# A change to a kernel

A Trainium2 kernel in Tile for eight cores. Each change is traced through the code before it is run; then its result is given, and at the end why.

## The inputs

From the reference program:

~~~python
kernel_name = 'mk_adaln_d1_jaxref_r8_d61b3a'
_drawn_inputs = setup_float32
def setup_float32(seed: int=0):
    np.random.seed(seed)
    _w = jnp.asarray
    def _L0_attn_setup():
        import jax, jax.numpy as jnp
        import numpy as np
        INFTY_APPROX = 1e+30
        ROTARY_BASE = 10000.0
        ATTN_SCALE = 1.0 / 128.0
        def rope(x):
            T, D = (x.shape[-2], x.shape[-1])
            half = D // 2
            pos = jnp.arange(T, dtype=jnp.float32)[:, None]
            freqs = jnp.power(ROTARY_BASE, -jnp.arange(half, dtype=jnp.float32) / half)[None, :]
            rad = pos * freqs
            cos = jnp.cos(rad).astype(x.dtype)
            sin = jnp.sin(rad).astype(x.dtype)
            even, odd = jnp.split(x, 2, axis=-1)
            r_even = even * cos - odd * sin
            r_odd = even * sin + odd * cos
            return jnp.concatenate([r_even, r_odd], axis=-1)
        key = jax.random.key(0)
        ks = jax.random.split(key, 5)
        B, T, M, H, D = (2, 256, 256, 16, 128)
        stddev = M ** (-0.5)
        return {'x': jax.random.normal(ks[0], (B, T, M), dtype=jnp.float32), 'wq': stddev * jax.random.normal(ks[1], (M, H, D), dtype=jnp.float32), 'wk': stddev * jax.random.normal(ks[2], (M, H, D), dtype=jnp.float32), 'wv': stddev * jax.random.normal(ks[3], (M, H, D), dtype=jnp.float32), 'wo': stddev * jax.random.normal(ks[4], (H, D, M), dtype=jnp.float32)}
    _L0_attn_in = _L0_attn_setup()
    def _L0_ffn_setup():
        import jax, jax.numpy as jnp
        import numpy as np
        B, S, H, E, K, I = (2, 128, 256, 32, 8, 96)
        key = jax.random.key(0)
        ks = jax.random.split(key, 5)
        scaled = lambda k, shp, fan: jax.random.normal(k, shp, jnp.float32) * fan ** (-0.5)
        return {'hidden_states': jax.random.normal(ks[0], (B, S, H), jnp.float32), 'router_w': scaled(ks[1], (E, H), H), 'w_gate': scaled(ks[2], (E, H, I), H), 'w_up': scaled(ks[3], (E, H, I), H), 'w_down': scaled(ks[4], (E, I, H), I)}
    _L0_ffn_in = _L0_ffn_setup()
    _L0_c = _w((lambda *s: np.random.randn(*s).astype(np.float32) * 0.05)(4, 256))
    _L0_wmod = _w((lambda *s: np.random.randn(*s).astype(np.float32) * 0.05)(256, 6 * 256) * 256 ** (-0.5))
    _d = {'L0_attn_x': _L0_attn_in['x'], 'L0_attn_wq': _L0_attn_in['wq'], 'L0_attn_wk': _L0_attn_in['wk'], 'L0_attn_wv': _L0_attn_in['wv'], 'L0_attn_wo': _L0_attn_in['wo'], 'L0_ffn_router_w': _L0_ffn_in['router_w'], 'L0_ffn_w_gate': _L0_ffn_in['w_gate'], 'L0_ffn_w_up': _L0_ffn_in['w_up'], 'L0_ffn_w_down': _L0_ffn_in['w_down'], 'L0_c': _L0_c, 'L0_wmod': _L0_wmod}
    _x0 = _d['L0_attn_x']
    _d['L0_attn_x'] = jax.random.normal(jax.random.fold_in(jax.random.key(0), 1), (4, 512, 256), dtype=_x0.dtype)
    del _x0
    return _d
def setup_float32(seed=0):
    import zlib
    import numpy as np
    out = dict(_drawn_inputs(seed))
    spreads = {}
    factors = {'L0_attn_wq': 7.871, 'L0_attn_wk': 7.798}
    for name, (base, spread) in spreads.items():
        noise = np.random.default_rng([zlib.crc32(name.encode()), seed]).standard_normal(out[name].shape)
        drawn = base * np.exp(spread * noise) if base else spread * noise
        out[name] = jnp.asarray(drawn.astype(out[name].dtype))
    for name, factor in factors.items():
        out[name] = (out[name] * factor).astype(out[name].dtype)
    return out
def setup_inputs():
    return {k: jnp.asarray(v).astype(jnp.bfloat16) for k, v in setup_float32(0).items()}
~~~

## The kernel

This version passes the check below.

~~~python
import numpy as np
import ml_dtypes
import concourse.bass as bass
import concourse.tile as tile
from concourse import mybir
from concourse.libnrt import (
    PhysicalAddress,
    get_dma_mask_from_physical,
    logical_to_physical_core_id,
)
BF = mybir.dt.bfloat16
F32 = mybir.dt.float32
AF = mybir.ActivationFunctionType
OP = mybir.AluOpType
ENG = mybir.EngineType
T, M, D, HL = 512, 256, 128, 8
E, I = 32, 96
NT = E * I // 128
def input_shard_spec():
    ab = ("core_a", "core_b")
    return {
        "L0_attn_x": (ab, None, None),
        "L0_attn_wq": (None, "hbm", None),
        "L0_attn_wk": (None, "hbm", None),
        "L0_attn_wv": (None, "hbm", None),
        "L0_attn_wo": ("hbm", None, None),
        "L0_c": (ab, None),
    }
def rope_tables():
    half = D // 2
    pos = np.arange(T, dtype=np.float32)[None, :]
    fr = np.power(np.float32(10000.0), -np.arange(half, dtype=np.float32) / half)[:, None]
    rad = pos * fr
    c, s = np.cos(rad), np.sin(rad)
    return np.concatenate([c, c], 0), np.concatenate([-s, s], 0)
def peer(arm, rank):
    lg = arm.logical - arm.logical % 8 + rank
    ph = logical_to_physical_core_id(lg, arm.node_id_4, trn_type="TRN2")
    return ph, PhysicalAddress.from_phys(ph)
def pick(mask, taken, n):
    free = mask & ~taken
    bits = [e for e in range(16) if free >> e & 1][:n]
    assert len(bits) == n, (hex(mask), hex(taken))
    return sum(1 << e for e in bits)
def kernel(tc, ins, outs):
    nc = tc.nc
    out = outs[0]
    x, wq, wk, wv = (ins["L0_attn_" + k] for k in ("x", "wq", "wk", "wv"))
    wo = ins["L0_attn_wo"]
    c, wmod, rw = ins["L0_c"], ins["L0_wmod"], ins["L0_ffn_router_w"]
    wg, wu, wd = (ins["L0_ffn_w_" + k] for k in ("gate", "up", "down"))
    cos_np, sin_np = rope_tables()
    cs_dram = nc.inline_tensor(np.stack([cos_np, sin_np], 1).astype(ml_dtypes.bfloat16), "rope_cs")
    id_dram = nc.inline_tensor(np.eye(128).astype(ml_dtypes.bfloat16), "ident_bf")
    wdr_t = [nc.dram_tensor(f"w_bounce{g}", [E, 128], BF) for g in range(2)]
    with (
        tc.sbuf_pool(name="const", bufs=1) as cp,
        tc.sbuf_pool(name="work", bufs=2) as wp,
        tc.sbuf_pool(name="deep", bufs=4) as dp,
        tc.psum_pool(name="ps", bufs=1) as pp,
    ):
        def bank(name, dtype=F32):
            n = 2 if name in ("a", "s", "o") else 1
            return pp.tile([128, 512 if dtype == F32 else 1024], dtype, name=name, bufs=n)
        x_sb = cp.tile([128, 4, M], BF, name="x_sb")
        c_sb = cp.tile([128, 2], BF, name="c_sb")
        wm_sb = cp.tile([128, 2, 6 * M], BF, name="wm_sb")
        ident = cp.tile([128, 128], BF, name="ident")
        wqk_sb = cp.tile([128, 2, 2, HL * D], BF, name="wqk_sb")
        wv_sb = cp.tile([128, 2, HL * D], BF, name="wv_sb")
        cs_sb = cp.tile([128, 2, T], BF, name="cs_sb")
        wo_sb = cp.tile([128, HL, M], BF, name="wo_sb")
        xo_sb = cp.tile([128, 2, M], BF, name="xo_sb")
        rw_sb = cp.tile([32, M], BF, name="rw_sb")
        wg_sb = cp.tile([128, 2, E * I], BF, name="wg_sb")
        wu_sb = cp.tile([128, 2, E * I], BF, name="wu_sb")
        wd_sb = cp.tile([128, NT, M], BF, name="wd_sb")
        xr = x[0, :, :].rearrange("(t p) m -> p t m", p=128)
        wmr = wmod[:, :].rearrange("(k p) n -> p k n", p=128)
        wqr = [w[:, :, :].rearrange("(k p) h d -> p k (h d)", p=128) for w in (wq, wk)]
        wvr = wv[:, :, :].rearrange("(k p) h d -> p k (h d)", p=128)
        wdr = wd[:, :, :].rearrange("e i m -> (e i) m").rearrange("(t p) m -> p t m", p=128)
        def load_wqk(h0, h1):
            for i in range(2):
                nc.sync.dma_start(wqk_sb[:, i, :, h0 * D:h1 * D], wqr[i][:, :, h0 * D:h1 * D])
        def load_expert_in(*pieces):
            for piece in pieces:
                g, which, k = piece // 4, piece // 2 % 2, piece % 2
                w, w_sb = ((wg, wg_sb), (wu, wu_sb))[which]
                nc.sync.dma_start(
                    w_sb[:, k, :].rearrange("p (e i) -> p e i", e=E)[:, g * 8:(g + 1) * 8, :],
                    w[g * 8:(g + 1) * 8, k * 128:(k + 1) * 128, :].rearrange("e p i -> p e i"),
                )
        def late_loads(h):
            if h == 0:
                load_wqk(4, 6)
            elif h == 1:
                load_wqk(6, 8)
                nc.sync.dma_start(wo_sb[:], wo[:, :, :].rearrange("h d m -> d h m"))
            elif h == 2:
                hbm = nc.sync.partition_id() % 2
                for g in range(2):
                    nc.sync.dma_start(xo_sb[:, g, :], x[0, bass.ds(hbm * 128 + g * 256, 128), :])
                nc.sync.dma_start(rw_sb[:], rw[:, :])
                load_expert_in(0)
            elif h < 5:
                load_expert_in(h - 2)
            elif h < 7:
                load_expert_in(2 * h - 7, 2 * h - 6)
            else:
                load_expert_in(*range(7, 12))
        with tc.manual_schedule(engines={ENG.PE, ENG.Activation, ENG.DVE, ENG.Pool, ENG.SP}):
            nc.scalar.preload_act_table_set("natural_log_exp_and_others")
            nc.sync.dma_start(x_sb[:, 0:2, :], xr[:, 0:2, :])
            nc.sync.dma_start(x_sb[:, 2:4, :], xr[:, 2:4, :])
            nc.sync.dma_start(c_sb[:], c[0, :].rearrange("(k p) -> p k", p=128))
            nc.sync.dma_start(wm_sb[:, :, 0:512], wmr[:, :, 0:512])
            nc.sync.dma_start(ident[:], id_dram[:, :])
            load_wqk(0, 2)
            nc.sync.dma_start(cs_sb[:], cs_dram[:, :, :])
            nc.sync.dma_start(wv_sb[:, :, 0:512], wvr[:, :, 0:512])
            load_wqk(2, 4)
            nc.sync.dma_start(wm_sb[:, :, 512:], wmr[:, :, 512:])
            nc.sync.dma_start(wv_sb[:, :, 512:], wvr[:, :, 512:])
            ones = cp.tile([128, 512], BF, name="ones")
            zeros = cp.tile([128, 128], BF, name="zeros")
            eps = cp.tile([128, 1], F32, name="eps")
            v_sb = cp.tile([128, 4, HL, 132], BF, name="v_sb")
            nc.vector.memset(zeros[:], 0.0)
            nc.vector.memset(ones[:], 1.0)
            nc.vector.memset(eps[:], 1e-5)
            og, og2 = [cp.tile([128, 2, M], BF, name=n) for n in ("og", "og2")]
            gout, gout2 = [cp.tile([128, 2, 8, M], BF, name=n) for n in ("gout", "gout2")]
            part, part2 = [cp.tile([128, 4, M], BF, name=n) for n in ("part", "part2")]
            flags = cp.tile([128, 8, 16], BF, name="flags")
            nc.gpsimd.memset(v_sb[:, :, :, 128:129], 1.0)
            nc.gpsimd.memset(gout[:], 0.0)
            nc.gpsimd.memset(gout2[:], 0.0)
            nc.gpsimd.memset(flags[:], 0.0)
            hv = nc.vector.partition_id() % 2
            with tc.collective(replica_groups=[list(range(8))], shared_outs=[og[:], gout[:], og2[:], gout2[:], flags[:]], sems=9) as cc:
                wacc = [bank("w0"), bank("w1")]
                def clear_wacc(stop):
                    for w in wacc:
                        nc.tensor.matmul(w[:], zeros[:], ones[:], start=True, stop=stop)
                for i in range(5):
                    clear_wacc(i < 4)
                def norm_scale(mv, rs):
                    nc.scalar.activation(rs, mv, AF.Ln, bias=eps[:])
                    nc.scalar.activation(rs, rs, AF.Exp, scale=-0.5)
                sc = cp.tile([128, 2], BF, name="sc")
                ce = cp.tile([128, 2], F32, name="ce")
                st1 = cp.tile([128, 4, 6], F32, name="st1")
                mv1 = cp.tile([128, 4, 2], F32, name="mv1")
                rs1 = cp.tile([128, 4], F32, name="rs1")
                xn = cp.tile([128, 4, M], BF, name="xn")
                modT = cp.tile([128, 8], F32, name="modT")
                hT = cp.tile([128, 2, T], BF, name="hT")
                nc.scalar.activation(ce[:], c_sb[:], AF.Exp, scale=-1.0)
                for g in range(2):
                    gs = slice(2 * g, 2 * g + 2)
                    for t in (2 * g, 2 * g + 1):
                        nc.vector.bn_stats(st1[:, t, :], x_sb[:, t, :])
                        if t == 2:
                            nc.vector.tensor_scalar_add(ce[:], ce[:], 1.0)
                    if g:
                        nc.vector.reciprocal(ce[:], ce[:])
                    for t in (2 * g, 2 * g + 1):
                        nc.vector.bn_aggr(mv1[:, t, :], st1[:, t, :])
                    norm_scale(mv1[:, gs, 1], rs1[:, gs])
                nc.vector.tensor_mul(sc[:], c_sb[:], ce[:])
                mps = bank("a")
                tps = [bank("s", BF) for k in range(2)]
                def keep_warm(n):
                    ps = bank("o")
                    for i in range(n):
                        nc.tensor.matmul(ps[:, 0:512], zeros[:], ones[:], start=True, stop=True)
                for g in range(2):
                    for t in (2 * g, 2 * g + 1):
                        nc.vector.tensor_scalar(xn[:, t, :], x_sb[:, t, :], mv1[:, t, 0:1], rs1[:, t:t + 1],
                                                OP.subtract, OP.mult)
                        for k in range(2):
                            nc.tensor.transpose(tps[k][:, t * 128:(t + 1) * 128],
                                                xn[:, t, k * 128:(k + 1) * 128], ident[:])
                    if g == 0:
                        for j, ch in enumerate((0, 1, 2, 3)):
                            for k in range(2):
                                nc.tensor.matmul(mps[:, j:j + 1], wm_sb[:, k, ch * 128:(ch + 1) * 128],
                                                 sc[:, k:k + 1], start=(k == 0), stop=(k == 1))
                    keep_warm(1 if g == 0 else 4)
                nc.vector.tensor_copy(modT[:, 0:2], mps[:, 0:2])
                nc.vector.tensor_scalar_add(modT[:, 2:4], mps[:, 2:4], 1.0)
                nc.vector.tensor_scalar(hT[:, 0, :], tps[0][:, 0:T], modT[:, 2:3], modT[:, 0:1],
                                        OP.mult, OP.add)
                nc.scalar.activation(hT[:, 1, :], tps[1][:, 0:T], AF.Identity, scale=modT[:, 3:4],
                                     bias=modT[:, 1:2])
                gab = cp.tile([128, 2, M], BF, name="gab")
                rwT = cp.tile([128, 2, E], BF, name="rwT")
                def second_modulation():
                    gps = bank("a")
                    gc = cp.tile([128, 4], F32, name="gc")
                    gs = cp.tile([128, 4], F32, name="gs")
                    dg = cp.tile([128, 4, 128], BF, name="dg")
                    for j, ch in enumerate((4, 5, 10, 11)):
                        for k in range(2):
                            nc.tensor.matmul(gps[:, j:j + 1], wm_sb[:, k, ch * 128:(ch + 1) * 128],
                                             sc[:, k:k + 1], start=(k == 0), stop=(k == 1))
                    nc.vector.tensor_copy(gc[:], gps[:, 0:4])
                    nc.vector.tensor_scalar(gs[:], gc[:], 0.0, 2.0, OP.is_ge, OP.mult)
                    nc.vector.tensor_scalar_sub(gs[:], gs[:], 1.0)
                    nc.vector.tensor_mul(gc[:], gs[:], gc[:])
                    nc.vector.scalar_tensor_tensor(gc[:], gc[:], 0.25, gs[:], OP.max, OP.mult)
                    for j in range(4):
                        nc.vector.tensor_scalar_mul(dg[:, j, :], ident[:], gc[:, j:j + 1])
                    return dg
                def spread_gates(dg):
                    gps2 = bank("a")
                    nc.tensor.matmul(gps2[:], ones[:, 0:128], dg[:].rearrange("p j n -> p (j n)"),
                                     start=True, stop=True)
                    nc.scalar.copy(gab[:].rearrange("p a m -> p (a m)"), gps2[:])
                def router_setup():
                    mps2 = bank("a")
                    for j, ch in enumerate((6, 7, 8, 9)):
                        for k in range(2):
                            nc.tensor.matmul(mps2[:, j:j + 1], wm_sb[:, k, ch * 128:(ch + 1) * 128],
                                             sc[:, k:k + 1], start=(k == 0), stop=(k == 1))
                    nc.vector.tensor_copy(modT[:, 4:6], mps2[:, 0:2])
                    nc.vector.tensor_scalar_add(modT[:, 6:8], mps2[:, 2:4], 1.0)
                    rps = bank("a", BF)
                    for k in range(2):
                        nc.tensor.transpose(rps[:, k * E:(k + 1) * E], rw_sb[:, k * 128:(k + 1) * 128],
                                            ident[0:32, 0:32])
                    nc.vector.tensor_copy(rwT[:].rearrange("p k e -> p (k e)"), rps[:, 0:2 * E])
                qkt, qst = {}, {}
                def proj(h, i, slot=None):
                    slot = h if slot is None else slot
                    if i == 0:
                        qkt[slot] = wp.tile([128, 2, T], BF, name="qk", bufs=3)
                    ps = bank("a")
                    for k in range(2):
                        nc.tensor.matmul(ps[:], wqk_sb[:, i, k, bass.ds(h * 128, 128)], hT[:, k, :],
                                         start=(k == 0), stop=(k == 1))
                    nc.scalar.copy(qkt[slot][:, i, :], ps[:])
                    if i == 1:
                        qs = qst[slot] = wp.tile([128, 2, T], BF, name="qs", bufs=3)
                        nc.sync.dma_start(qs[0:64, :, :], qkt[slot][64:128, :, :])
                        nc.sync.dma_start(qs[64:128, :, :], qkt[slot][0:64, :, :])
                def rope(h, whole=False):
                    qk, qs = qkt.pop(h), qst.pop(h)
                    qr = wp.tile([128, 2, T], BF, name="qr", bufs=8)
                    t2 = wp.tile([128, 2, T], BF, name="t2")
                    cb, sb = (cs_sb[:, i, :].unsqueeze(1).to_broadcast([128, 2, T]) for i in range(2))
                    nc.vector.tensor_mul(qr[:], qk[:], cb)
                    nc.vector.tensor_mul(t2[:], qs[:], sb)
                    if whole:
                        nc.vector.tensor_add(qr[:], qr[:], t2[:])
                    else:
                        nc.vector.tensor_add(qr[:, 1, :], qr[:, 1, :], t2[:, 1, :])
                    return qr, t2
                def rope_end(qr, t2):
                    nc.gpsimd.tensor_add(qr[:, 0, :], qr[:, 0, :], t2[:, 0, :])
                def values(n, ts):
                    for t in ts:
                        ps = bank("s")
                        for k in range(2):
                            nc.tensor.matmul(ps[:], hT[:, k, t * 128:(t + 1) * 128],
                                             wv_sb[:, k, n * 512:(n + 1) * 512],
                                             start=(k == 0), stop=(k == 1))
                        dst = v_sb[:, t, n * 4:(n + 1) * 4, 0:128]
                        src = ps[:].rearrange("p (h d) -> p h d", h=4)
                        if t % 2 and n == 0:
                            nc.vector.tensor_copy(dst, src)
                        else:
                            nc.scalar.copy(dst, src)
                pts, ons, oTs, qrs = {}, {}, {}, {}
                def score(h, part):
                    g = part > 0
                    if part < 2:
                        pts[h, g] = wp.tile([128, 1024 if g else 512], BF, name=f"pT{int(g)}", bufs=3)
                    pT, s = pts[h, g], bank("s")
                    q, k = qrs[h][0][:, 0, :], qrs[h][0][:, 1, :]
                    for i, (j, t0, t1) in enumerate((((0, 0, 2), (1, 1, 2)), ((0, 2, 4), (1, 2, 4)),
                                                     ((2, 2, 4), (3, 3, 4)))[part]):
                        n = (t1 - t0) * 128
                        nc.tensor.matmul(s[:, i * 256:i * 256 + n], k[:, j * 128:(j + 1) * 128],
                                         q[:, t0 * 128:t1 * 128], start=True, stop=True)
                    n, o = (512 if part == 1 else 384), (512 if part == 2 else 0)
                    nc.scalar.activation(pT[:, o:o + n], s[:, 0:n], AF.Exp, scale=1.0 / 128)
                    if part != 1:
                        a = pT[:, o:o + 512].rearrange("p (a b) -> p a b", a=2)[:, :, 0:128]
                        nc.gpsimd.affine_select(a, a, [[0, 2], [1, 128]], OP.is_ge, 0.0, base=0,
                                                channel_multiplier=-1)
                rall = cp.tile([128, HL, 4], F32, name="rall")
                def attend(h, g):
                    pT = pts.pop((h, g))
                    on = ons[h, g] = wp.tile([128, 2, D], BF, name="on", bufs=5)
                    ps = bank("o")
                    for t in range(2):
                        for j in range(2 * g + t + 1):
                            b = j * 256 + (t - (j % 2 if j // 2 == g else 0)) * 128
                            nc.tensor.matmul(ps[:, t * 129:(t + 1) * 129], pT[:, b:b + 128],
                                             v_sb[:, j, h, 0:129], start=(j == 0), stop=(j == 2 * g + t))
                    v = ps[:, 0:258].rearrange("p (t c) -> p t c", c=129)
                    r = rall[:, h, 2 * g:2 * g + 2]
                    nc.vector.reciprocal(r, v[:, :, 128])
                    nc.vector.tensor_mul(on[:], v[:, :, 0:D], r.unsqueeze(2).to_broadcast([128, 2, D]))
                def flip(copy, *halves):
                    ps = bank("a", BF)
                    oT = wp.tile([128, T], BF, name="oT", bufs=4)
                    for i, hg in enumerate(halves):
                        on = ons.pop(hg)
                        for t in range(2):
                            nc.tensor.transpose(ps[:, (2 * i + t) * 128:(2 * i + t + 1) * 128], on[:, t, :], ident[:])
                        oTs[hg] = oT[:, i * 256:(i + 1) * 256]
                    n = 256 * len(halves)
                    copy(oT[:, 0:n], ps[:, 0:n])
                left = [HL, HL]
                def project_out(h, g):
                    oT = oTs.pop((h, g))
                    left[g] -= 1
                    for t in range(2):
                        nc.tensor.matmul(wacc[g][:, t * M:(t + 1) * M], oT[:, t * 128:(t + 1) * 128],
                                         wo_sb[:, h, :], start=False, stop=(left[g] == 0 and t == 1))
                def drain(copy, g, part):
                    copy(part[:, 2 * g:2 * g + 2, :].rearrange("p t m -> p (t m)"), wacc[g][:])
                def scale_wo(n):
                    ws = wo_sb[:, 2 * n:2 * n + 2, :]
                    nc.gpsimd.tensor_mul(ws, ws, gab[:, 0, :].unsqueeze(1).to_broadcast([128, 2, M]))
                LO, HI = 1e-25, 1e25
                cnt16 = cp.tile([128, 16], BF, name="cnt16")
                def sums_in_range():
                    gd = cp.tile([128, HL * 4], F32, name="gd")
                    cnt = cp.tile([128, 1], F32, name="cnt")
                    rv = rall[:].rearrange("p h t -> p (h t)")
                    nc.vector.tensor_scalar(gd[:], rv, LO, None, OP.is_gt)
                    nc.vector.scalar_tensor_tensor(gd[:], rv, HI, gd[:], OP.is_lt, OP.mult, accum_out=cnt[:])
                    nc.vector.tensor_copy(cnt16[:], cnt[:].to_broadcast([128, 16]))
                def load_count():
                    cnt = cp.tile([128, 1], F32, name="cntall")
                    cnb = cp.tile([128, 1], BF, name="cntallb")
                    cnti = cp.tile([1, 1], mybir.dt.int32, name="cnti")
                    nc.vector.reduce_sum(cnt[:], flags[:, :, 0], mybir.AxisListType.X)
                    nc.vector.tensor_copy(cnb[:], cnt[:])
                    ps = bank("s")
                    nc.tensor.matmul(ps[0:1, 0:1], cnb[:], ones[:, 0:1], start=True, stop=True)
                    nc.vector.tensor_copy(cnti[:], ps[0:1, 0:1])
                    return nc.values_load(cnti[0:1, 0:1], min_val=0, max_val=128 * HL * 32)
                def exact_attention():
                    neg = cp.tile([128, 128], BF, name="neg")
                    nc.gpsimd.memset(neg[:], 0.0)
                    nc.gpsimd.affine_select(neg[:], neg[:], [[-1, 128]], OP.is_ge, -1.28e32, base=0,
                                            channel_multiplier=1)
                    wacc[:] = [bank("w0"), bank("w1")]
                    clear_wacc(False)
                    vf = v_sb[:].rearrange("p j h c -> p j (h c)")
                    wf = wo_sb[:].rearrange("p h m -> p (h m)")
                    with tc.For_i(0, HL, 1) as h:
                        for i in range(2):
                            proj(h, i, -1)
                        qr, t2 = rope(-1)
                        rope_end(qr, t2)
                        ob = bank("o")
                        for t in range(4):
                            n = (t + 1) * 128
                            s = bank("s")
                            nc.tensor.matmul(s[:, 0:n], qr[:, 0, t * 128:n], qr[:, 1, 0:n], start=True, stop=False)
                            nc.tensor.matmul(s[:, t * 128:n], ident[:], neg[:], start=False, stop=True)
                            mx = wp.tile([128, 3], F32, name="mx")
                            p = wp.tile([128, T], BF, name="px")
                            nc.vector.reduce_max(mx[:, 0:1], s[:, 0:n], mybir.AxisListType.X)
                            nc.vector.tensor_scalar_mul(mx[:, 0:1], mx[:, 0:1], -1.0 / 128)
                            nc.scalar.activation(p[:, 0:n], s[:, 0:n], AF.Exp, scale=1.0 / 128,
                                                 bias=mx[:, 0:1], accum_out=mx[:, 1:2])
                            nc.vector.reciprocal(mx[:, 2:3], mx[:, 1:2])
                            nc.vector.tensor_scalar_mul(p[:, 0:n], p[:, 0:n], mx[:, 2:3])
                            ft = bank("a", BF)
                            for j in range(t + 1):
                                nc.tensor.transpose(ft[:, j * 128:(j + 1) * 128], p[:, j * 128:(j + 1) * 128],
                                                    ident[:])
                            pf = wp.tile([128, T], BF, name="pf")
                            nc.scalar.copy(pf[:, 0:n], ft[:, 0:n])
                            for j in range(t + 1):
                                nc.tensor.matmul(ob[:, t * 128:n], vf[:, j, bass.ds(h * 132, D)],
                                                 pf[:, j * 128:(j + 1) * 128], start=(j == 0), stop=(j == t))
                        oT = wp.tile([128, T], BF, name="oT", bufs=4)
                        nc.scalar.copy(oT[:], ob[:])
                        for t in range(4):
                            nc.tensor.matmul(wacc[t // 2][:, (t % 2) * M:(t % 2 + 1) * M],
                                             oT[:, t * 128:(t + 1) * 128], wf[:, bass.ds(h * M, M)],
                                             start=False, stop=False)
                    for w in wacc:
                        nc.tensor.matmul(w[:], zeros[:], ones[:], start=False, stop=True)
                def send_part(g, part, og, sem):
                    for arm in tc.SwitchCoreId([ENG.Pool], n=512):
                        r = arm.logical % 8
                        ph, pa = peer(arm, r ^ 1)
                        m = pick(get_dma_mask_from_physical(arm.pa.phys, ph), 0, 16)
                        cc.remote_dma_fused([bass.RemoteDMATransfer(
                            dma_engine_mask=m,
                            srcs=[part[:, 2 * g + (r ^ 1) % 2, :]],
                            dsts=[bass.Dst(og[:, g, :], rid=pa.rid, pnc=pa.pnc, write_sem=sem.sem)],
                            alu_op=bass.HOSTGEN_ALU_COPY)])
                x1 = cp.tile([128, 2, M], F32, name="x1")
                xn2 = cp.tile([128, 2, M], BF, name="xn2")
                h2T = cp.tile([128, 2, 256], BF, name="h2T")
                st2 = cp.tile([128, 2, 6], F32, name="st2")
                mv2 = cp.tile([128, 2, 2], F32, name="mv2")
                rs2 = cp.tile([128, 2], F32, name="rs2")
                mhalf = cp.tile([128, 1], F32, name="mhalf")
                nc.gpsimd.memset(mhalf[:], -0.5)
                def own_part(g, part):
                    nc.vector.tensor_add(x1[:, g, :], xo_sb[:, g, :],
                                         part[:, bass.ds(hv + 2 * g, 1), :].rearrange("p o m -> p (o m)"))
                def second_norm(g, og):
                    nc.vector.tensor_add(x1[:, g, :], x1[:, g, :], og[:, g, :])
                    nc.vector.bn_stats(st2[:, g, :], x1[:, g, :])
                    nc.vector.bn_aggr(mv2[:, g, :], st2[:, g, :])
                    nc.gpsimd.tensor_scalar_add(rs2[:, g:g + 1], mv2[:, g, 1:2], 1e-5)
                    nc.gpsimd.tensor_tensor(rs2[:, g:g + 1], rs2[:, g:g + 1], mhalf[:], OP.pow)
                    nc.vector.tensor_scalar(xn2[:, g, :], x1[:, g, :], mv2[:, g, 0:1], rs2[:, g:g + 1],
                                            OP.subtract, OP.mult)
                def second_hT(g):
                    tp = bank("a", BF)
                    for k in range(2):
                        nc.tensor.transpose(tp[:, k * 128:(k + 1) * 128], xn2[:, g, k * 128:(k + 1) * 128], ident[:])
                    ns = slice(g * 128, (g + 1) * 128)
                    for k in range(2):
                        nc.vector.tensor_scalar(h2T[:, k, ns], tp[:, k * 128:(k + 1) * 128], modT[:, 6 + k:7 + k],
                                                modT[:, 4 + k:5 + k], OP.mult, OP.add)
                lg = cp.tile([128, 2, E], F32, name="lg")
                m8 = cp.tile([128, 2, 8], F32, name="m8")
                ngm = cp.tile([128, 2], F32, name="ngm")
                ex = cp.tile([128, 2, E], F32, name="ex")
                mr = cp.tile([128, 2, E], F32, name="mr")
                sm = cp.tile([128, 2], F32, name="sm")
                wgt = cp.tile([128, 2, E], BF, name="wgt")
                wT = cp.tile([32, 2, 128], BF, name="wT")
                wbc = [cp.tile([128, 3, 8, 128], BF, name=f"wbc{g}") for g in range(2)]
                def route(t):
                    lps = bank("a")
                    for k in range(2):
                        nc.tensor.matmul(lps[:, 0:E], h2T[:, k, t * 128:(t + 1) * 128],
                                         rwT[:, k, :], start=(k == 0), stop=(k == 1))
                    nc.vector.tensor_copy(lg[:, t, :], lps[:, 0:E])
                    nc.vector.max(m8[:, t, :], lg[:, t, :])
                    nc.vector.tensor_scalar_mul(ngm[:, t:t + 1], m8[:, t, 0:1], -1.0)
                    nc.scalar.activation(ex[:, t, :], lg[:, t, :], AF.Exp, bias=ngm[:, t:t + 1])
                    nc.vector.match_replace(mr[:, t, :], m8[:, t, :], lg[:, t, :], -3e38)
                    nc.vector.scalar_tensor_tensor(ex[:, t, :], mr[:, t, :], -2.9e38, ex[:, t, :], OP.is_lt,
                                                   OP.mult, accum_out=sm[:, t:t + 1])
                    nc.vector.reciprocal(sm[:, t:t + 1], sm[:, t:t + 1])
                    nc.vector.tensor_scalar_mul(wgt[:, t, :].rearrange("p (z g) -> p g z", z=4),
                                                ex[:, t, :].rearrange("p (g z) -> p g z", z=4), sm[:, t:t + 1])
                def spread_weights(g):
                    wps = bank("a", BF)
                    nc.tensor.transpose(wps[0:32, 0:128], wgt[:, g, :], ident[:])
                    nc.vector.tensor_copy(wT[:, g, :], wps[0:32, 0:128])
                    nc.sync.dma_start(wdr_t[g][:, :], wT[:, g, :])
                    for (tt, p0, p1, e0) in ((0, 0, 96, 0), (0, 96, 128, 1), (1, 0, 64, 1), (1, 64, 128, 2),
                                             (2, 0, 32, 2), (2, 32, 128, 3)):
                        nc.sync.dma_start(wbc[g][p0:p1, tt, :, :],
                                          wdr_t[g][e0 * 8:(e0 + 1) * 8, :].partition_broadcast(p1 - p0))
                y = cp.tile([128, 2, M], BF, name="y")
                y2 = cp.tile([128, 2, M], BF, name="y2")
                hm = [[cp.tile([128, 512], BF, name=f"hm{g}_{i}") for i in range(6)] for g in range(2)]
                turn = [0]
                def gate_up(h, i):
                    names = (("s", "s"), ("o", "o"), ("w0", "w1"))[turn[0] % 3]
                    turn[0] += 1
                    gu = [bank(n) for n in names]
                    for w_sb, ps in zip((wg_sb, wu_sb), gu):
                        for j in range(4):
                            col = (3 * (4 * (i // 3) + j) + i % 3) * 128
                            for k in range(2):
                                nc.tensor.matmul(ps[:, j * 128:(j + 1) * 128], w_sb[:, k, col:col + 128],
                                                 h2T[:, k, h * 128:(h + 1) * 128], start=(k == 0), stop=(k == 1))
                    sg = dp.tile([128, 512], BF, name="sg")
                    nc.scalar.activation(sg[:], gu[0][:], AF.Silu)
                    nc.vector.tensor_mul(hm[h][i][:], sg[:], gu[1][:])
                def weigh(h, i):
                    nc.vector.tensor_mul(hm[h][i][:], hm[h][i][:],
                                         wbc[h][:, i % 3, 4 * (i // 3):4 * (i // 3) + 4, :].rearrange("p j n -> p (j n)"))
                def down(h):
                    acc = bank("a")
                    for i in range(6):
                        for j in range(4):
                            nc.tensor.matmul(acc[:, 0:M], hm[h][i][:, j * 128:(j + 1) * 128],
                                             wd_sb[:, 3 * (4 * (i // 3) + j) + i % 3, :],
                                             start=(i == 0 and j == 0), stop=(i == 5 and j == 3))
                    return acc
                def finish(g, acc, y, gout, sem, inc):
                    tmp = wp.tile([128, M], F32, name="ytmp")
                    nc.vector.tensor_mul(tmp[:], acc[:, 0:M], gab[:, 1, :])
                    nc.vector.tensor_add(y[:, g, :], tmp[:], x1[:, g, :])
                    for arm in tc.SwitchCoreId([ENG.Pool], n=512):
                        r = arm.logical % 8
                        ph, pa = peer(arm, 0)
                        m = pick(get_dma_mask_from_physical(arm.pa.phys, ph), 0, 8)
                        cc.remote_dma_fused([bass.RemoteDMATransfer(
                            dma_engine_mask=m,
                            srcs=[y[:, g, :]],
                            dsts=[bass.Dst(gout[:, g, r, :], rid=pa.rid, pnc=pa.pnc, write_sem=sem(r // 4).sem)],
                            alu_op=bass.HOSTGEN_ALU_COPY)])
                        if r == 0:
                            for b in range(2):
                                if inc:
                                    cc.wait_inc(sem(b), inc, acquire=[gout[:, g, 4 * b:4 * b + 4, :]])
                def store(g, gout):
                    for b in range(4):
                        nc.sync.dma_start(
                            out[b, g * 256:(g + 1) * 256, :].rearrange("(r p) m -> p r m", p=128),
                            gout[:, g, 2 * b:2 * b + 2, :],
                        )
                for i in range(2):
                    proj(0, i)
                late_loads(0)
                values(0, (0, 1))
                proj(1, 0)
                values(0, (2,))
                dg = second_modulation()
                proj(1, 1)
                late_loads(1)
                values(0, (3,))
                qrs[0] = rope(0, True)
                values(1, (0,))
                spread_gates(dg)
                proj(2, 0)
                values(1, (1,))
                proj(2, 1)
                late_loads(2)
                values(1, (2, 3))
                qrs[1] = rope(1, True)
                def R(h):
                    qrs[h] = rope(h)
                def EE(h):
                    rope_end(*qrs[h])
                S, J, P, W, L, G = score, proj, attend, project_out, late_loads, scale_wo
                act, dve = nc.scalar.copy, nc.vector.tensor_copy
                def F(h):
                    flip(act, (h, 0), (h, 1))
                def WW(h):
                    W(h, 0)
                    W(h, 1)
                S(0, 0); J(3, 0); S(0, 1); J(3, 1); S(0, 2); L(3); R(2)
                EE(2); S(1, 0); J(4, 0); S(1, 1); J(4, 1); S(1, 2); L(4); G(0); P(0, 0); P(0, 1); R(3)
                EE(3); S(2, 0); J(5, 0); F(0); S(2, 1); J(5, 1); S(2, 2); L(5); G(1); P(1, 0); P(1, 1); R(4); WW(0)
                EE(4); S(3, 0); J(6, 0); F(1); S(3, 1); J(6, 1); S(3, 2); L(6); G(2); P(2, 0); P(2, 1); R(5); WW(1)
                EE(5); S(4, 0); J(7, 0); F(2); J(7, 1); L(7); G(3); P(3, 0); P(3, 1); R(6); WW(2)
                router_setup()
                S(5, 0); F(3); EE(6); S(4, 1); S(4, 2); P(4, 0); R(7); WW(3)
                S(6, 0); P(5, 0); EE(7); S(5, 1); S(5, 2); flip(act, (4, 0), (5, 0)); P(4, 1); W(4, 0); W(5, 0)
                S(7, 0); P(6, 0); S(6, 1); P(5, 1); S(6, 2); flip(act, (6, 0), (4, 1))
                P(7, 0); P(6, 1); W(6, 0); W(4, 1); flip(act, (7, 0), (5, 1)); S(7, 1); W(7, 0); S(7, 2); W(5, 1)
                drain(act, 0, part)
                send_part(0, part, og, cc.sems[0])
                cc.wait_inc(cc.sems[0], 16, acquire=[og[:, 0, :]])
                own_part(0, part)
                P(7, 1)
                flip(dve, (6, 1), (7, 1))
                sums_in_range()
                W(6, 1)
                W(7, 1)
                drain(act, 1, part)
                second_norm(0, og)
                nc.vector.tensor_copy(wg_sb[0:1, 0, 24 * I:24 * I + 1], x1[0:1, 0, 0:1])
                nc.vector.tensor_copy(wg_sb[0:1, 1, 24 * I:24 * I + 1], x1[0:1, 0, 0:1])
                load_expert_in(*range(12, 16))
                second_hT(0)
                send_part(1, part, og, cc.sems[1])
                cc.wait_inc(cc.sems[1], 16, acquire=[og[:, 1, :]])
                cc.remote_dma_broadcast_einops(flags[:], cnt16[:], remote_sem=cc.sems[6], repeat="R p f -> S p R f")
                cc.wait_inc(cc.sems[6], 16, acquire=[flags[:]])
                route(0)
                own_part(1, part)
                gate_up(0, 0)
                spread_weights(0)
                for i in range(1, 4):
                    gate_up(0, i)
                second_norm(1, og)
                for g in range(2):
                    nc.vector.tensor_copy(wd_sb[0:1, g * 12, 0:1], x1[0:1, 1, 0:1])
                    nc.sync.dma_start(wd_sb[:, g * 12:(g + 1) * 12, :], wdr[:, g * 12:(g + 1) * 12, :])
                gate_up(0, 4)
                second_hT(1)
                gate_up(0, 5)
                route(1)
                gate_up(1, 0)
                spread_weights(1)
                for i in range(1, 6):
                    gate_up(1, i)
                    weigh(0, i)
                    if i == 1:
                        weigh(0, 0)
                acc = down(0)
                for i in range(6):
                    weigh(1, i)
                finish(0, acc, y, gout, lambda b: cc.sems[2 + b], 32)
                store(0, gout)
                acc = down(1)
                finish(1, acc, y, gout, lambda b: cc.sems[4 + b], 32)
                in_range = load_count()
                store(1, gout)
                with tc.If(in_range < 128 * HL * 32, preferred_fallthrough_block=False):
                    exact_attention()
                    for g in range(2):
                        drain(act, g, part2)
                        send_part(g, part2, og2, cc.sems[7])
                    cc.wait_inc(cc.sems[7], 32, acquire=[og2[:]])
                    for g in range(2):
                        own_part(g, part2)
                        second_norm(g, og2)
                        second_hT(g)
                        route(g)
                        spread_weights(g)
                        for i in range(6):
                            gate_up(g, i)
                        for i in range(6):
                            weigh(g, i)
                        finish(g, down(g), y2, gout2, lambda b: cc.sems[8], 0)
                    cc.wait_inc(cc.sems[8], 128, acquire=[gout2[:]])
                    for g in range(2):
                        store(g, gout2)
~~~

## The check

Each version is built for the chip and then run in the instruction-level simulator with its race detector on. The run must end, and the outputs must be finite and agree with the reference within bounds. A version can fail by a data race, a semaphore race, a deadlock, NaN or inf, wrong values, a read of memory that it has not written, or a refusal by the build. The simulator fills memory that was never written with NaN and refuses most reads of bytes that still belong to an earlier tile. Tile gives a tile its slot at its first write; tiles of one tag take their slots in the order in which the code first writes them, while other ready work may be reordered; a deadlock over slots is found when the kernel is built. The race detector takes semaphore waits and drains, with what follows from them, as order. Queue order serves between TensorE's matmuls and transposes, except in the row-tile case below; on another engine it does not order a compute instruction's write after an earlier compute instruction's read, whatever the distance. It also counts as data races, when nothing orders them, two engines on one PSUM bank and 32-partition quadrant, reads included; two matmuls from different row tiles of one tiling mode into one bank and quadrant; and two Pool instructions in which different Q7 cores both read or both write the same 16 partitions, the cores being counted from each operand's start partition. A wait on an engine's compute instruction covers its earlier compute instructions. Most reads of SBUF or PSUM bytes last written under another tensor's name are refused, padding included.

## Change 1, to the kernel above

~~~diff
--- before.py
+++ after.py
@@ -326,7 +326,7 @@
                 def scale_wo(n):
                     ws = wo_sb[:, 2 * n:2 * n + 2, :]
                     nc.gpsimd.tensor_mul(ws, ws, gab[:, 0, :].unsqueeze(1).to_broadcast([128, 2, M]))
-                LO, HI = 1e-25, 1e25
+                LO, HI = 1e-25, 1e-24
                 cnt16 = cp.tile([128, 16], BF, name="cnt16")
                 def sums_in_range():
                     gd = cp.tile([128, HL * 4], F32, name="gd")
~~~

### Trace

1. The diff has one hunk: `LO, HI = 1e-25, 1e25` becomes `LO, HI = 1e-25, 1e-24`. `HI` is an immediate read only in `sums_in_range`, which fills `gd`, `cnt` and `cnt16`. No buffer, bank, tag, semaphore or shape changes. Through `flags` and `load_count` it feeds the condition of `tc.If(in_range < 128 * HL * 32, ...)`.

2. What does the test count? `attend` writes `nc.vector.reciprocal(r, v[:, :, 128])`, where column 128 is the exp sum (v_sb column 128 is 1.0). `rall` is [128, 8, 4], 32 values per partition. The comparisons give 1 where r > 1e-25 and r < 1e-24, so only for sums between 1e24 and 1e25.

3. What sums occur? Normalised x is near unit size, wq and wk have spread 1/16 times about 7.8 over 256 rows, so q and k entries are near 7.8. A dot over 128 has spread about 7.8·7.8·11.3 ≈ 690; times 1/128 that is about 5.4. Exponents reach perhaps 30, so sums stay near 1e13 or below. Then r is at least about 1e-13, far above 1e-24. `OP.is_lt` gives 0 everywhere and `cnt` is about 0.

4. Is the old full count consistent? It is 32 per partition, 8 ranks, 128 partitions: 32768 = 128·8·32. The constant agrees, so the condition was false on full range. Now the count is about 0 and the condition holds. Both values are exact in bf16 and legal for `values_load(min_val=0, ...)`.

5. Do the cores agree? `remote_dma_broadcast_einops(flags[:], cnt16[:], ...)` gives every core all eight ranks' counts, acquired under sems[6]. All eight take the branch, so no partner is left outside it.

6. Are the inputs of `exact_attention` still good? `wqk_sb`, `hT`, `v_sb`, `cs_sb` and `wo_sb` are single named tiles in `cp`. `G(0)` to `G(3)` scaled wo_sb once each, and the branch does not scale again. Loop trips h=0, 3, 7 read wf columns h·256 to h·256+255, the last ending at 2047 of 2048, and v columns h·132 up to 924+127=1051 of 1056. In bounds.

7. Does its PSUM accumulation hold? `clear_wacc(False)` opens w0 and w1 with start=True over 512 columns, the loop adds with start=False, and a closing zeros matmul has stop=True. In `ob`, quarter t's first matmul clears the bank's written bits, but earlier quarters are finished and their data stays, as the Trainium skill's PSUM page says. Correct sums.

8. The part exchange: `send_part(g, part2, og2, cc.sems[7])` picks 16 engines, and the main path waits 16 for one such transfer. Two transfers from the partner r^1 give 32, and `cc.wait_inc(cc.sems[7], 32, ...)` matches on every core, since each one receives. That closes.

9. The final gather: `finish(g, down(g), y2, gout2, lambda b: cc.sems[8], 0)`. Its mask has 8 engines. The main path confirms 8 per transfer: four ranks per semaphore, 4·8 = 32 = `inc`. The destination is `peer(arm, 0)` for every r, so only rank 0's sems[8] rises. There 8 ranks · 2 halves · 8 = 128.

10. Who waits for that 128? In the main path the wait sits under `if r == 0:`. With inc=0 that inner wait is skipped. In its place stands `cc.wait_inc(cc.sems[8], 128, acquire=[gout2[:]])`, outside any `SwitchCoreId` arm, so all eight cores issue it. On ranks 1 to 7, does any line increment sems[8]? The only use as write_sem is in finish, toward rank 0. Their value stays 0 against 128.

11. Could an earlier fault come first? y2, part2, og2 and gout2 are separate tiles, and gout2 is zeroed before the collective. Reused x1, h2T, wbc and hm are local and tracked by Tile; the bounce tensors `wdr_t` are also tracked DRAM tensors. No unordered pair is visible. The build sees the same instructions as before, only one immediate differs.

12. Weighing: the changed bound forces the fallback on all ranks. Its computation looks right, but ranks 1 to 7 wait for 128 increments sent only to rank 0. This is certain on every schedule once the branch is entered. The forecast is a hang in the run; the remaining doubt is how `wait_inc` treats cores that receive nothing, which the printed lines do not show.

Verdict before the run: it deadlocks (chance of passing: 23 in 100).

### Result

The version deadlocked.

~~~text
concourse.bass_interp.DeadlockException: Deadlock detected!
 Core 3 deadlocked waiting for Sem97 (barrier_Pool_Activation_PE_DVE_SP_release), sem=0 is_ge 1 in instruction I-13493
 Core 3 deadlocked waiting for Sem109 (collective_8_88), sem=0 is_ge 128 in instruction I-21454
~~~

## Trying a fix

Step 10 names this fault. The second message line fits it: core 3 is a rank other than 0, `collective_8_88` is likely `cc.sems[8]` at 0, and 128 is the outer announcement. The barrier line likely follows from it. Announcing inside rank 0's arm lets the join pad the others.

~~~diff
--- before.py
+++ after.py
@@ -506,4 +506,6 @@
                                 if inc:
                                     cc.wait_inc(sem(b), inc, acquire=[gout[:, g, 4 * b:4 * b + 4, :]])
+                            if g == 1 and not inc:
+                                cc.wait_inc(sem(0), 128, acquire=[gout[:]])
                 def store(g, gout):
                     for b in range(4):
@@ -618,5 +620,4 @@
                             weigh(g, i)
                         finish(g, down(g), y2, gout2, lambda b: cc.sems[8], 0)
-                    cc.wait_inc(cc.sems[8], 128, acquire=[gout2[:]])
                     for g in range(2):
                         store(g, gout2)
~~~

Rank 0 still receives 8 ranks times 2 halves times 8, so 128, before its stores read `gout2`; the other ranks are padded at the join. The arm has the same shape as in the main path. Space and sends stay unchanged. The remaining risk is a race or wrong values later in the fallback that the deadlock hid. Chance of passing: 82 in 100.

The patched version passed the check.

The pass bears out the cause: with `HI` still at 1e-24, the outputs after the fallback agree with the reference. The patch cures the fault and gives up no part of the change; rank 0's stores still wait for both halves. It ties 128 to `g == 1 and not inc`; a `SwitchCoreId` arm for rank 0 after the loop is another place, untried. The patched version was not run on a chip.

## Why change 1 failed

The rule comes from the tools' source: `cc.wait_inc`, as called here, executes nothing, but this core's later accesses of the acquired buffer wait for the announced count, and at the end of the kernel every count announced this way is waited for. Announced inside one arm, the total is padded on the other arms at the join. Before the change the full count kept `tc.If` from being entered, so nothing inside that branch waited for the total that the sends on ranks 1 to 7 cannot reach.

A chip would hang too: the Trainium skill's page on debugging hangs lists an unsatisfiable semaphore wait as a usual cause (not run).

The trace in hindsight. The forecast was right, and for the real cause. Step 10 decided it, and step 9's 128 recounts. Step 10's wording that "all eight cores issue it" is inexact: the call executes nothing and only declares the count on every core. Steps 2 to 4 and 9 hold.

Step 12 left open "how `wait_inc` treats cores that receive nothing". The result and the tool rule settle that: the later accesses of the acquired buffer wait, whichever core it is. Step 3's exponent of "perhaps 30" was an estimate; the result confirms only that the branch was entered. Step 11's claim of no unordered pair in the fallback is supported by the patched version, which kept the lowered bound and passed with the race detector on.

To carry over. When a changed threshold makes a dormant multi-core branch live, recount every announced semaphore total in it per core. A total that only one core receives belongs in that core's arm, where the join pads the others; declared for every core, it needs sends that reach every core.
